# A change to a kernel

A Trainium2 kernel in raw Bass. Each change is traced through the code before it is run; then its result is given, and at the end why.

## The inputs

From the reference program:

~~~python
kernel_name = 'mk_decoder_preln_d1_seqx_r4_6eade0'
~~~

The reference program's inputs, by name, type and shape:

~~~text
x: float32 [8, 256, 256]
ctx_768: float32 [8, 77, 192]
L0_attn_w_qkv: float32 [768, 256]
L0_attn_w_proj: float32 [256, 256]
L0_attn_b_proj: float32 [256]
L0_attn_q_gamma: float32 [16]
L0_attn_q_beta: float32 [16]
L0_attn_k_gamma: float32 [16]
L0_attn_k_beta: float32 [16]
L0_xattn_Wq: float32 [256, 256]
L0_xattn_bq: float32 [256]
L0_xattn_Wk: float32 [192, 256]
L0_xattn_bk: float32 [256]
L0_xattn_Wv: float32 [192, 256]
L0_xattn_bv: float32 [256]
L0_xattn_W1: float32 [256, 512]
L0_xattn_b1: float32 [512]
L0_xattn_W2: float32 [512, 256]
L0_xattn_b2: float32 [256]
L0_ffn_wg: float32 [8, 256]
L0_ffn_w1: float32 [8, 512, 256]
L0_ffn_w3: float32 [8, 512, 256]
L0_ffn_w2: float32 [8, 256, 512]
~~~

## The kernel

This version passes the check below. Parts that the changes do not touch are left out, as marked.

~~~python
from contextlib import ExitStack
import numpy as np
import concourse.bass as bass
from concourse import mybir
from concourse.alu_op_type import AluOpType as ALU
F32, BF16, I32 = mybir.dt.float32, mybir.dt.bfloat16, mybir.dt.int32
ACT = mybir.ActivationFunctionType
X = mybir.AxisListType.X
P = 128
NB, S, D = 8, 256, 256
H, HD = 16, 16
M = 77
TEXT = 192
TT = S // P
KC = D // P
HID = 512
E = 8
TOKENS = NB * S
TERMS = 3
PRODUCTS = 6
STORED = 4
Q_STORES = ((0, 0, 3), (3, 0, 1))
K_STORES = ((0, 2, 1), (1, 0, 1), (2, 0, 2))
Q_LOADS = ((0, 0, 4), (4, 0, 2))
K_LOADS = ((0, 0, 4), (4, 2, 2))
ROWS = HD * PRODUCTS
AUG = ROWS + TERMS
# ... lines 28 to 31 left out
STORES = 16 * (len(Q_STORES) + len(K_STORES))
SELF_SCORED = (range(0, 6), range(6, 12), range(12, H), range(0))
CROSS_SCORED = (range(0, 8), range(8, H), range(0), range(0))
HEADS = [8 * c + 2 * j + half for c in range(2) for half in range(2) for j in range(4)]
# ... lines 36 to 42 left out
class Round:
    def __init__(self, own, pair=None):
        self.own, self.pair, self.side = own, pair, own % 2
    def count(self, per, more=0):
        known = per * self.own + more
        return known if self.pair is None else self.pair * (2 * per) + known
    def turns(self, per, more=0):
        known = per * (self.own // 2) + more
        return known if self.pair is None else self.pair * per + known
    def next(self):
        return Round(self.own + 1, self.pair)
    def previous(self):
        return Round(self.own - 1, self.pair)
    @property
    def first(self):
        return self.pair is None and self.own == 0
    @property
    def final(self):
        return self.pair is None and self.own == BLOCKS - 1
    def at(self, shift):
        if self.pair is None and not 0 <= self.own + shift < NB:
            return None
        return Round(self.own + shift, self.pair)
    @property
    def last_two(self):
        return self.pair is None and self.own >= BLOCKS - 2
    @property
    def last(self):
        return self.pair is None and self.own == NB - 1
def rounds(eng, body, after=0):
    for own in range(2):
        body(Round(own))
    with eng.Fori(0, (NB - 4) // 2) as pair:
        body(Round(2, pair))
        body(Round(3, pair))
    for own in range(NB - 2, NB + after):
        body(Round(own))
def blocks(eng, body, last=False):
    for own in range(3):
        body(Round(own))
    with eng.Fori(0, (BLOCKS - 3) // 2 - last) as pair:
        body(Round(3, pair))
        body(Round(4, pair))
# ... lines 86 to 91 left out
def decoder_layer(nc, t, out):
    ctx = ExitStack()
    with ctx:
# ... lines 95 to 98 left out
        qk_terms = nc.dram_tensor("qk_terms", [NB, 2, STORED, D, S], BF16, kind="Internal").ap()
        x1_dram = nc.dram_tensor("x1_dram", [NB, P, TT, D], F32, kind="Internal").ap()
        q2_terms = nc.dram_tensor("q2_terms", [NB, STORED, D, S], BF16, kind="Internal").ap()
        k2_terms = nc.dram_tensor("k2_terms", [NB, STORED, D, M], BF16, kind="Internal").ap()
        v2_dram = nc.dram_tensor("v2_dram", [NB, M, H * 2 * HD], F32, kind="Internal").ap()
# ... lines 104 to 114 left out
        xnT = [carve(KC * S).rearrange("p (k s) -> p k s", k=KC) for _ in range(2)]
# ... lines 116 to 119 left out
        terms = [carve(TT * TERMS * D).bitcast(BF16).rearrange("p (t a c) -> p t a c", t=TT, a=TERMS)
                 for _ in range(2)]
        qkT = [carve(2 * TERMS * KC * S // 2).bitcast(BF16).rearrange("p (q a c s) -> p q a c s", q=2, a=TERMS, s=S)
# ... lines 123 to 128 left out
        vpad = [carve(TT * H * 2 * HD).rearrange("p (t h d) -> p t h d", t=TT, h=H) for _ in range(2)]
        tables = carve(3 * TT * 2 * HD).rearrange("p (a t q d) -> p a t q d", a=3, t=TT, q=2)
        affine = carve(4 * 2 * HD).rearrange("p (a q d) -> p a q d", a=4, q=2)
        angles = carve(2 * TT * HD).rearrange("p (a t d) -> p a t d", a=2, t=TT)
# ... lines 133 to 136 left out
        qst = [sb(f"qst{i}", [P, H, S], BF16) for i in range(2)]
        kst = [sb(f"kst{i}", [P, H, S], BF16) for i in range(2)]
        k2st = [sb(f"k2st{i}", [P, H, M], BF16) for i in range(2)]
        v2pad = [sb(f"v2pad{i}", [P, 1, H, 2 * HD]) for i in range(2)]
        probs = sb("probs", [P, 2, GROUP, 2 * S])
        x_all = probs[:, :, :, :].rearrange("p a b c -> p (a b c)").rearrange("p (t c) -> p t c", c=D)
        k2f = qst[0][:, :, :].rearrange("p h s -> p (h s)").bitcast(F32)[:, 0:KC * NB * M]
        k2parts = qst[1][:, :, :].rearrange("p h s -> p (h s)")[:, 0:TERMS * KC * NB * M].rearrange(
            "p (a c b m) -> p a c b m", a=TERMS, c=KC, b=NB)
# ... lines 146 to 154 left out
        onesrow = sb("onesrow", [P, 2, 2 * HD])
# ... lines 156 to 162 left out
        xn2T = sb("xn2T", [P, KC, S])
        q2both = sb("q2both", [P, 2 * KC, S])
        q2f, q2rest = q2both[:, 0:KC, :], q2both[:, KC:, :]
        hidT = q2both[:, :, :]
        q2T = [sb(f"q2T{i}", [P, TERMS, KC, S], BF16) for i in range(2)]
        attnT = sb("attnT", [P, 2, S])
        recip = sb("recip", [P, 2, S])
        maxes = sb("maxes", [P, H, TT])
        mrest = sb("mrest", [P, TT, H])
        mterms = sb("mterms", [P, TT, P // H, H], BF16)
        mT = sb("mT", [TERMS * H, S], BF16)
# ... lines 174 to 209 left out
        flat_k = [q[:, :, :].rearrange("p h s -> p (h s)").bitcast(F32) for q in kst]
# ... lines 211 to 227 left out
        s_ones = sem("s_ones")
        s_tab = sem("s_tab")
        s_k2ps, s_k2f, s_k2t, s_k2st = sem("s_k2ps"), sem("s_k2f"), sem("s_k2t"), sem("s_k2st")
# ... lines 231 to 240 left out
        def attention_sems(tag):
            return {n: sem(f"{tag}_{n}") for n in (
                "sq", "max", "mterms", "mTps", "mT", "st", "exp", "av", "attn", "vpad")} | {
                "aug": [sem(f"{tag}_aug{i}") for i in range(2)],
                "stack": [[sem(f"{tag}_stack{i}{half}") for half in range(2)] for i in range(2)]}
        def last_scored(scored):
            return max(g for g in range(GROUPS) if len(scored[g]))
        A = attention_sems("a")
# ... lines 249 to 302 left out
        def norm_into(dst, src):
            for tt in range(TT):
                last = nc.vector.tensor_scalar(dst[:, tt, 0:D], src[:, tt, :], stats[:, tt, 0:1],
                                               rstd[:, tt:tt + 1], ALU.subtract, ALU.mult)
            return last
        def pe_score(pe, A, r, slot, keys, kstk):
            h = HEADS[slot]
            if slot % HALF == 0:
                pe.wait_ge(A["stack"][r.side][slot // HALF], r.turns(LOADS, LOADS))
            if slot == 0:
                wait(pe, A["mT"], r.count(1))
            wait(pe, A["max"], r.count(H, slot - 1))
            for qt in range(TT):
                last = nc.tensor.matmul(bank[slot % 2][:, qt * keys:(qt + 1) * keys],
                                        qst[r.side][0:ROWS, h, qt * P:(qt + 1) * P],
                                        kstk[r.side][0:ROWS, h, :], start=True, stop=True)
            last.then_inc(A["sq"], 1)
        def dve_max(dve, A, r, slot, keys):
            dve.wait_ge(A["sq"], r.count(H, slot + 1))
            if slot == 0:
                wait(dve, A["mterms"], r.count(1))
            nc.vector.tensor_reduce(maxes[:, HEADS[slot], :],
                                    bank[slot % 2][:, 0:TT * keys].rearrange("p (t k) -> p t k", t=TT),
                                    axis=X, op=ALU.max).then_inc(A["max"], 1)
        def dve_split_max(dve, A, r):
            dve.drain()
            wait(dve, A["mTps"], r.count(1))
            nc.vector.tensor_scalar(mrest[:], maxes[:, :, :].rearrange("p h t -> p t h"), -1.0, None, ALU.mult)
            for a in range(TERMS):
                dve.drain()
                last = nc.vector.tensor_copy(mterms[:, :, a, :], mrest[:])
                if a < TERMS - 1:
                    dve.drain()
                    nc.vector.tensor_tensor(mrest[:], mrest[:], mterms[:, :, a, :], ALU.subtract)
            last.then_inc(A["mterms"], 1)
        def pe_max_rows(pe, A, r):
            pe.wait_ge(A["mterms"], r.count(1, 1))
            for qt in range(TT):
                last = nc.tensor.transpose(bank16[0][:, qt * P:(qt + 1) * P],
                                           mterms[:, qt, :, :].rearrange("p a h -> p (a h)"), ident[:])
            last.then_inc(A["mTps"], 1)
        def act_max_rows(act, A, r):
            act.wait_ge(A["mTps"], r.count(1, 1))
            if not (r.pair is None and r.own == 0):
                act.wait_ge(A["aug"][1 - r.side], r.previous().turns(16 * TERMS, 16 * TERMS))
            nc.scalar.copy(mT[:], bank16[0][0:TERMS * H, 0:S]).then_inc(A["mT"], 1)
        def sp_max_rows(sp, A, r):
            sp.wait_ge(A["mT"], r.count(1, 1))
            for a in range(TERMS):
                sp.dma_start(qst[r.side][ROWS + a:ROWS + a + 1, :, :], mT[a * H:(a + 1) * H, :]
                             ).then_inc(A["aug"][r.side], 16)
        def store_parts(sp, dst, parts, stores, done):
            for group, part, n in stores:
                sp.dma_start(dst[group:group + n].rearrange("a (c p) s -> p a c s", p=P),
                             parts[:, part:part + n]).then_inc(done, 16)
        def load_half(sp, A, r, half, q_dram, k_dram, kstk):
            wait(sp, A["st"], r.count(H, (half + 1) * HALF - 2 * H))
            for stk, terms_dram, loads in ((qst, q_dram, Q_LOADS), (kstk, k_dram, K_LOADS)):
                for to, at, n in loads:
                    src = terms_dram[at:at + n].rearrange("a (d h) s -> (a d) h s", h=H)
                    sp.dma_start(stk[r.side][to * HD:(to + n) * HD, half * HALF:(half + 1) * HALF, :],
                                 src[:, half * HALF:(half + 1) * HALF, :]).then_inc(A["stack"][r.side][half], 16)
        def pe_exponents(pe, A, r, slots, keys, kstk):
            tiles, size = (keys + P - 1) // P, min(P, keys)
            for slot in slots:
                if slot == 0:
                    pe.wait_ge(A["aug"][r.side], r.turns(16 * TERMS, 16 * TERMS))
                wait(pe, A["exp"], r.count(H, slot - 1))
                for kt in range(tiles):
                    last = nc.tensor.matmul(bank[2 + slot % 2][0:size, kt * S:(kt + 1) * S],
                                            kstk[r.side][0:AUG, HEADS[slot], kt * P:kt * P + size],
                                            qst[r.side][0:AUG, HEADS[slot], :], start=True, stop=True)
                last.then_inc(A["st"], 1)
        def act_exp(act, A, r, slots, keys):
            tiles, size = (keys + P - 1) // P, min(P, keys)
            for slot in slots:
                g = slot // GROUP
                if slot % GROUP == 0:
                    wait(act, A["av"], r.count(GROUPS, g - 1))
                act.wait_ge(A["st"], r.count(H, slot + 1))
                nc.scalar.activation(probs[0:size, g % 2, slot % GROUP, 0:tiles * S],
                                     bank[2 + slot % 2][0:size, 0:tiles * S], ACT.Exp).then_inc(A["exp"], 1)
        def pe_values(pe, A, r, g, kind, keys, vp):
            tiles, size = (keys + P - 1) // P, min(P, keys)
            chunk, half = g // 2, g % 2
            if kind == 0:
                pe.wait_ge(A["exp"], r.count(H, (g + 1) * GROUP))
                if half == 0:
                    wait(pe, A["attn"], r.count(2, chunk - 1))
            for kt in range(tiles):
                for j in range(GROUP):
                    lhs = (vp[r.side][0:size, kt, HEADS[g * GROUP + j], :] if kind == 0
                           else onesrow[0:size, half, :])
                    last = nc.tensor.matmul(
                        bank[4 + chunk][32 * j:32 * j + 32, kind * S:(kind + 1) * S], lhs,
                        probs[0:size, g % 2, j, kt * S:(kt + 1) * S],
                        start=(kind == 0 and half == 0 and kt == 0),
                        stop=(half == 1 and kt == tiles - 1),
# ... lines 401 to 403 left out
        def pe_round(pe, A, r, scored, keys, kstk, vp, values_ready, early, late):
            for g in range(GROUPS):
# ... lines 406 to 410 left out
                for slot in scores[0:2]:
                    pe_score(pe, A, r.at(1), slot, keys, kstk)
                if g == last_scored(scored) + 1 and r.at(0) and r.at(1):
                    pe_max_rows(pe, A, r.at(1))
# ... lines 415 to 421 left out
                for slot in scores[2:]:
                    pe_score(pe, A, r.at(1), slot, keys, kstk)
# ... lines 424 to 426 left out
        def act_round(act, A, r, scored, keys, late):
            for g in range(GROUPS):
                if r.at(0):
                    act_exp(act, A, r, range(g * GROUP, g * GROUP + 2), keys)
                    if g == last_scored(scored) + 1 and r.at(1):
                        act_max_rows(act, A, r.at(1))
                    act_exp(act, A, r, range(g * GROUP + 2, (g + 1) * GROUP), keys)
                late(r, g)
        def dve_round(dve, A, r, scored, keys, next_done, late):
            for g in range(GROUPS):
                if r.at(0) and r.at(1):
                    for slot in scored[g]:
                        dve_max(dve, A, r.at(1), slot, keys)
                    if g == last_scored(scored):
                        dve_split_max(dve, A, r.at(1))
# ... lines 442 to 446 left out
        def dve_attn(dve, A, r, chunk, next_done):
            dve.wait_ge(A["av"], r.count(GROUPS, 2 * chunk + 2))
            if chunk == 0:
                wait(dve, next_done, r.count(1))
            nc.vector.reciprocal(recip[:, chunk, :], bank[4 + chunk][:, S:])
            dve.drain()
            nc.vector.tensor_tensor(attnT[:, chunk, :], bank[4 + chunk][:, 0:S], recip[:, chunk, :], ALU.mult
                                    ).then_inc(A["attn"], 1)
        @block.sync
        def _(sp):
            for name, tile in context:
                sp.dma_start(tile, t[name]).then_inc(loaded_ctx, 16)
            sp.dma_start(x_all[:, 0:2 * TT, :], t["x"][:, 0:2 * TT, :]).then_inc(x_first, 16)
# ... lines 460 to 491 stand in the diff
            rounds(sp, project)
            def residual(r):
                wait(sp, a_x1, r.count(1, -1))
                sp.dma_start(resid[r.side][:], t["x"][:, bass.ds(r.count(TT), TT), :]
                             ).then_inc(a_res[r.side], 16)
            def load_expert(e):
                sp.dma_start(moe[:, bass.ds(e, 1), :], t["moe"][:, bass.ds(e, 1), :]).then_inc(c_moe, 16)
            def store_residual(r):
                sp.wait_ge(a_x1, r.count(1, 1))
                sp.dma_start(x1_dram[r.count(1)], x_new[r.side][:]).then_inc(a_x1st[r.side], 16)
# ... lines 502 to 508 stand in the diff
            def self_round(r):
                if r.at(0) and r.at(1):
                    load(r.at(1), 1)
                if r.at(0):
                    residual(r)
                if r.pair is not None:
                    load_expert(r.count(1, -2))
                if r.at(-1):
                    store_residual(r.at(-1))
                if r.at(0) and r.at(2):
                    load(r.at(2), 0)
                if r.at(0) and r.at(1):
                    sp_max_rows(sp, A, r.at(1))
                if r.at(-2):
                    store_queries(r.at(-2))
            rounds(sp, self_round)
            def load(r, half):
                load_half(sp, C, r, half, q2_terms[r.count(1)], k2_terms[r.count(1)], k2st)
# ... lines 527 to 534 left out
            sp_max_rows(sp, C, Round(0))
# ... lines 536 to 548 left out
            def store_out(r):
                sp.wait_ge(c_x2, r.count(1, 1))
                sp.dma_start(out[bass.ds(r.count(S), S), :].rearrange("(t p) c -> p t c", p=P),
                             x_new[r.side][:]).then_inc(c_out[r.side], 16)
            def cross_round(r):
# ... lines 554 to 557 left out
                if r.pair is not None:
# ... lines 559 to 563 left out
                if r.at(0) and r.at(1):
                    sp_max_rows(sp, C, r.at(1))
            rounds(sp, cross_round, after=2)
# ... lines 567 to 569 left out
                at = sp.value_load(filled_i[0:1, e:e + 1], min_val=e * REGION, max_val=e * REGION + TOKENS)
                sp.dma_start(routed[bass.ds(at, P), :], padding[:]).then_inc(m_pad, 16)
            sp.wait_ge(m_pad, 16 * (E + 1))
            for i in range(2):
                sp.wait_ge(c_scatter[i], 16 * 2 * TT * NB // 2)
            sp.wait_ge(m_table, 1)
            def block_rows(r):
                at = sp.value_load(block_i[0:1, 0, bass.ds(r.count(1), 1)], min_val=0, max_val=SPARE)
                wait(sp, m_gate, r.count(1, -1))
                wait(sp, m_xTps, r.count(1, -1))
                sp.dma_start(xs[r.side], routed[bass.ds(at, P), :]).then_inc(m_xs[r.side], 16)
            blocks(sp, block_rows)
        @block.gpsimd
        def _(pool):
# ... lines 584 to 589 stand in the diff
                    pool.wait_ge(p_n, r.count(TT, tt + 1))
                    src = normed[:, tt, :].rearrange("p (q d h) -> p q d h", q=2, h=H)
                    dst = rotated[:, tt, :].rearrange("p (q d h) -> p q d h", q=2, h=H)
                    for lo, hi in ((0, HD // 2), (HD // 2, 0)):
                        turn = tables[:, 1, tt, :, lo:lo + HD // 2].unsqueeze(3).broadcast_to([P, 2, HD // 2, H])
                        nc.gpsimd.tensor_tensor(dst[:, :, lo:lo + HD // 2, :], src[:, :, hi:hi + HD // 2, :],
                                                turn, ALU.mult)
# ... lines 597 to 626 stand in the diff
                src = values[:, bass.ds(r.count(TT), TT), :].rearrange("p t (h two d) -> p t h two d", two=2, d=HD)
                dst = vpad[r.side].rearrange("p t (h two) d -> p t h two d", two=2)
                for half in range(2):
                    last = nc.gpsimd.tensor_copy(dst[:, :, :, half, half * HD:(half + 1) * HD],
                                                 src[:, :, :, half, :])
                last.then_inc(A["vpad"], 1)
            def self_round(r):
                if r.at(0) and r.at(1):
                    spread_values(r.at(1))
                if r.at(0):
                    pool.wait_ge(a_res[r.side], r.turns(16, 16))
                    nc.gpsimd.tensor_tensor(resid[r.side][:], resid[r.side][:],
                                            bias_p[:, :].unsqueeze(1).broadcast_to([P, TT, D]),
# ... lines 640 to 645 left out
            rounds(pool, self_round, after=1)
# ... lines 647 to 671 left out
            rounds(pool, cross_round, after=2)
            for i in range(2):
                pool.wait_ge(c_out[i], 16 * NB // 2)
            def add_rows(r):
                wait(pool, m_added, r.count(16))
                pool.wait_ge(m_res, r.count(1, 1))
                nc.gpsimd.tensor_tensor(tokens[:], tokens_of[:, bass.ds(r.count(1), 1)],
                                        onesrow[:, 0, HD:HD + 1].bitcast(I32), ALU.add)
# ... lines 680 to 687 left out
        def _(act):
            for i in range(4):
                act.wait_ge(s_k2ps, i + 1)
                nc.scalar.copy(k2f[:, i * (NB * M // 2):(i + 1) * (NB * M // 2)],
                               bank[2 + i % 2][:, 0:NB * M // 2]).then_inc(s_k2f, 1)
# ... lines 693 to 715 left out
            for b in range(NB):
# ... lines 717 to 719 left out
                src = bank[2 + b % 2][0:M, 0:D].rearrange("p (h two d) -> p h two d", two=2, d=HD)
                dst = v2pad[b % 2][0:M, 0, :, :].rearrange("p (h two) d -> p h two d", two=2)
                for half in range(2):
                    last = nc.scalar.copy(dst[:, :, half, half * HD:(half + 1) * HD], src[:, :, half, :])
                last.then_inc(s_v2, 1)
            def project(r):
                if r.at(0):
                    act.wait_ge(p_sum, r.count(1, 1))
                    nc.scalar.activation(spread, spread, ACT.Sqrt).then_inc(p_root, 1)
                if r.at(0) and r.at(1):
                    squares(r.at(1))
                if r.at(0) and r.at(2):
                    evacuate_xT(r.at(2))
                if r.at(-1):
                    r = r.at(-1)
                    wait(act, p_store[r.side], r.turns(STORES))
                    for i in range(2 * TT):
                        tt, qk = i // 2, i % 2
                        act.wait_ge(p_qTps, r.count(2 * TT, i + 1))
                        nc.scalar.copy(
# ... lines 740 to 746 stand in the diff
                    act.wait_ge(a_q2ps, r.count(1, 1))
                    wait(act, a_q2t, r.count(1))
                    for c in range(KC):
                        last = nc.scalar.activation(q2f[:, c, :], bank[6][:, c * S:(c + 1) * S], ACT.Identity,
                                                    bias=bias_q[:, c:c + 1], scale=HD ** -0.5)
                    last.then_inc(a_q2f, 1)
                if g == 3 and r.at(-1):
                    r = r.at(-1)
# ... lines 755 to 761 stand in the diff
                    r = r.at(-2)
                    act.wait_ge(c_xTps, r.count(1, 1))
                    wait(act, c_logit, r.count(1))
                    nc.scalar.copy(xn2T[:], bank[7][:, :].rearrange("p (k s) -> p k s", k=KC)).then_inc(c_xT, 1)
                if g == 1 and r.at(-1):
                    r = r.at(-1)
                    act.wait_ge(c_h, r.count(1, 1))
                    wait(act, c_y, r.count(1))
                    for c in range(HID // P):
                        last = nc.scalar.activation(hidT[:, c, :], bank[6 + c // 2][:, (c % 2) * S:(c % 2 + 1) * S],
                                                    ACT.Relu, bias=bias_1[:, c:c + 1])
                    last.then_inc(c_hT, 1)
                if g == 2 and r.at(-2):
# ... lines 775 to 778 left out
            act_max_rows(act, C, Round(0))
            rounds(act, lambda r: act_round(act, C, r, CROSS_SCORED, M, late), after=2)
# ... lines 781 to 804 left out
        def _(dve):
            def row_variance(tiles):
                for first in range(tiles.start, tiles.stop, 4 * TT):
                    group = range(first, min(first + 4 * TT, tiles.stop))
                    for i, tile in enumerate(group):
                        nc.vector.bn_stats(row_moments[:, i, :], x_all[:, tile, :])
                    dve.drain()
                    for i, tile in enumerate(group):
# ... lines 813 to 815 left out
            def norm_rows(r):
                rows = x_all[:, bass.ds(r.count(TT), TT), :]
                wait(dve, p_xTps, r.count(1, -1))
                for tt in range(TT):
                    last = nc.vector.tensor_scalar(xn[r.side][:, tt, :], rows[:, tt, :],
                                                   row_stats[:, bass.ds(r.count(TT, tt), 1), 0],
                                                   row_rstd[:, bass.ds(r.count(TT, tt), 1)], ALU.subtract, ALU.mult)
# ... lines 823 to 831 left out
            nc.vector.tensor_scalar(wmean, wmean, 1.0 / HD, None, ALU.mult)
            dve.drain()
            for k in range(KC):
                w = wqkv[:, k, 0:2 * D].rearrange("p (q d h) -> p q d h", q=2, h=H)
                mean = wmean[:, k, :].rearrange("p (q h) -> p q h", q=2).unsqueeze(2).broadcast_to([P, 2, HD, H])
                last = nc.vector.tensor_tensor(w, w, mean, ALU.subtract)
            last.then_inc(s_tab, 1)
            dve.drain()
            for tt in range(TT):
                cos = angles[:, 0, tt, :].unsqueeze(1).broadcast_to([P, 2, HD])
                sin = angles[:, 1, tt, :].unsqueeze(1).broadcast_to([P, 2, HD])
# ... lines 843 to 852 left out
            for a in range(3):
                last = nc.vector.tensor_scalar(tables[:, a, :, 0, :], tables[:, a, :, 0, :], HD ** -0.5, None,
# ... lines 855 to 866 left out
            def project(r):
                here, before = r.at(0), r.at(-1)
                if here:
                    for tt in range(TT):
                        dve.wait_ge(p_sq, r.count(TT, tt + 1))
                        nc.vector.tensor_reduce(spread[:, tt * 2 * H:(tt + 1) * 2 * H].rearrange("p (q h) -> p q h", q=2),
                                                square[:, tt, :].rearrange("p (q d h) -> p q h d", q=2, h=H),
                                                axis=X, op=ALU.add)
                    dve.drain()
                    nc.vector.tensor_scalar(spread, spread, 1.0 / HD, 1e-6, ALU.mult, ALU.add).then_inc(p_sum, 1)
                if here and r.at(2):
                    norm_rows(r.at(2))
                if before:
                    parts = terms[before.side]
                    dve.drain()
                    dve.wait_ge(p_rot, before.count(TT, TT))
                    nc.vector.tensor_tensor(direct, direct, rotated, ALU.add)
                    dve.drain()
                    wait(dve, p_qTps, before.count(2 * TT, -2 * TT))
                    nc.vector.tensor_copy(parts[:, :, 0, :], direct)
                if here:
                    dve.wait_ge(p_root, r.count(1, 3))
                    nc.vector.reciprocal(spread, spread)
                if before:
                    dve.drain()
                    nc.vector.tensor_tensor(direct, direct, parts[:, :, 0, :], ALU.subtract)
                    dve.drain()
                    nc.vector.tensor_copy(parts[:, :, 1, :], direct)
                    dve.drain()
                    nc.vector.tensor_tensor(parts[:, :, 2, :], direct, parts[:, :, 1, :], ALU.subtract
                                            ).then_inc(p_terms, 1)
                if here:
                    dve.drain()
                    for tt in range(TT):
                        inverse = spread[:, tt * 2 * H:(tt + 1) * 2 * H].rearrange("p (q h) -> p q h", q=2)
                        nc.vector.tensor_tensor(normed[:, tt, :].rearrange("p (q d h) -> p q d h", q=2, h=H),
                                                bank[QK_BANKS[r.side][tt]][:, :].rearrange("p (q d h) -> p q d h",
                                                                                           q=2, h=H),
                                                inverse.unsqueeze(2).broadcast_to([P, 2, HD, H]), ALU.mult
                                                ).then_inc(p_n, 1)
                    dve.drain()
                    for tt in range(TT):
                        nc.vector.tensor_tensor(
# ... lines 910 to 916 stand in the diff
                parts = q2T[r.side]
                nc.vector.tensor_copy(parts[:, 0, :, :], q2f)
                dve.drain()
                nc.vector.tensor_tensor(q2rest, q2f, parts[:, 0, :, :], ALU.subtract)
                dve.drain()
                nc.vector.tensor_copy(parts[:, 1, :, :], q2rest)
# ... lines 923 to 931 stand in the diff
                if g == 1 and r.at(-1):
                    r = r.at(-1)
                    dve.wait_ge(a_proj, r.count(1, 1))
                    dve.wait_ge(a_resb, r.count(1, 1))
                    wait(dve, a_x1st[r.side], r.turns(16))
                    nc.vector.tensor_tensor(x_new[r.side][:], bank[6][:, :].rearrange("p (t c) -> p t c", t=TT),
                                            resid[r.side][:], ALU.add).then_inc(a_x1, 1)
                    dve.drain()
                    moments_of(dve, x_new[r.side], 1e-5).then_inc(a_var, 1)
                elif g == 2:
                    if r.at(-1):
                        dve.wait_ge(a_rstd, r.at(-1).count(1, 1))
                        wait(dve, a_xTps, r.at(-1).count(1))
# ... lines 945 to 947 left out
            def self_round(r):
                dve_round(dve, A, r, SELF_SCORED, S, a_proj, late)
            rounds(dve, self_round, after=1)
            for slot in range(H):
                dve_max(dve, C, Round(0), slot, M)
            dve_split_max(dve, C, Round(0))
            self_round(Round(NB + 1))
            def choose(r):
# ... lines 956 to 976 left out
                nc.vector.tensor_tensor(gap[:], best[1][:], best[0][:], ALU.subtract).then_inc(c_gap, 1)
# ... lines 978 to 1027 left out
            rounds(dve, lambda r: dve_round(dve, C, r, CROSS_SCORED, M, c_h, late), after=2)
            dve.drain()
            nc.vector.tensor_copy(filled_i[:], filled[:]).then_inc(m_filled, 1)
            nc.vector.tensor_tensor(step_f[:], filled[:], region_at[:], ALU.subtract)
# ... lines 1032 to 1048 left out
            nc.vector.tensor_tensor(of_block, past[:, :, 0:E], past[:, :, 1:], ALU.subtract)
# ... lines 1050 to 1100 left out
        def _(pe):
            pe.wait_ge(loaded_ctx, 16 * len(context))
            for i in range(4):
                c, half = i // 2, i % 2
                if i >= 2:
                    pe.wait_ge(s_k2f, i - 1)
                for k in range(KC):
                    last = nc.tensor.matmul(bank[2 + i % 2][:, 0:NB * M // 2], wk[:, k, c * P:(c + 1) * P],
                                            ctxT[:, k, half * (NB * M // 2):(half + 1) * (NB * M // 2)],
                                            start=(k == 0), stop=(k == KC - 1))
                last.then_inc(s_k2ps, 1)
            def turn_rows(r):
                pe.wait_ge(p_xn, r.count(1, 1))
                wait(pe, p_xT, r.count(1))
                for tt in range(TT):
                    for k in range(KC):
                        last = nc.tensor.transpose(bank[6][:, k * S + tt * P:k * S + (tt + 1) * P],
# ... lines 1118 to 1137 left out
            pe.wait_ge(s_k2f, 4)
# ... lines 1139 to 1146 left out
            def project(r):
                if r.at(0) and r.at(1):
                    multiply(r.at(1))
                if r.at(0) and r.at(2):
                    turn_rows(r.at(2))
                if r.at(-1):
                    r = r.at(-1)
                    pe.wait_ge(p_terms, r.count(1, 1))
                    for i in range(2 * TT):
                        tt, qk = i // 2, i % 2
                        wait(pe, p_qT, r.count(2 * TT, i - 1))
                        for a in range(TERMS):
                            for c in range(KC):
                                n = a * KC + c
                                last = nc.tensor.transpose(
# ... lines 1162 to 1172 stand in the diff
            def late(r, g):
                if g == 0 and r.at(-2):
                    r = r.at(-2)
                    pe.wait_ge(a_xT, r.count(1, 1))
                    pe.wait_ge(a_x1, r.count(1, 1))
                    for c in range(KC):
                        for k in range(KC):
                            last = nc.tensor.matmul(bank[6][:, c * S:(c + 1) * S], wq[:, k, c * P:(c + 1) * P],
                                                    xn2T[:, k, :], start=(k == 0), stop=(k == KC - 1))
                    last.then_inc(a_q2ps, 1)
                if g == 1 and r.at(-1):
                    r = r.at(-1)
                    pe.wait_ge(A["attn"], r.count(2, 2))
                    wait(pe, a_q2f, r.count(1))
                    for tt in range(TT):
                        for c in range(KC):
                            last = nc.tensor.matmul(bank[6][:, tt * D:(tt + 1) * D], attnT[:, c, tt * P:(tt + 1) * P],
                                                    wp[:, c, :], start=(c == 0), stop=(c == KC - 1))
                    last.then_inc(a_proj, 1)
                if g == 3 and r.at(-1):
                    r = r.at(-1)
                    pe.wait_ge(a_xn, r.count(1, 1))
                    wait(pe, a_xT, r.count(1))
                    for tt in range(TT):
                        for k in range(KC):
                            last = nc.tensor.transpose(bank[7][:, k * S + tt * P:k * S + (tt + 1) * P],
                                                       xn2[:, tt, k * P:(k + 1) * P], identf[:])
# ... lines 1200 to 1208 stand in the diff
            pe.wait_ge(A["max"], H * NB)
            pe.wait_ge(A["mT"], NB)
            for slot in range(H):
                pe_score(pe, C, Round(0), slot, M, k2st)
            self_round(Round(NB + 1))
            pe_max_rows(pe, C, Round(0))
            pe.wait_ge(A["exp"], H * NB)
            pe.wait_ge(a_q2f, NB)
            pe.wait_ge(loaded2, 16 * len(later))
            def early(r, g):
                if g == 1 and r.at(-2):
                    route(r.at(-2))
                if g == 3 and r.at(-2):
                    rank(r.at(-2))
            def late(r, g):
                if g == 0 and r.at(-2):
                    r = r.at(-2)
                    pe.wait_ge(c_xn, r.count(1, 1))
                    for tt in range(TT):
                        for k in range(KC):
                            last = nc.tensor.transpose(bank[7][:, k * S + tt * P:k * S + (tt + 1) * P],
                                                       rows3[r.side][:, tt, k * P:(k + 1) * P], identf[:])
                    last.then_inc(c_xTps, 1)
                if g == 1 and r.at(-1):
# ... lines 1233 to 1236 left out
                    for c in range(HID // P):
                        for k in range(KC):
                            last = nc.tensor.matmul(bank[6 + c // 2][:, (c % 2) * S:(c % 2 + 1) * S],
# ... lines 1240 to 1268 left out
            rounds(pe, lambda r: pe_round(pe, C, r, CROSS_SCORED, M, k2st, v2pad, values_ready, early, late), after=2)
# ... lines 1270 to 1324 left out
def layouts(x, ctx, w):
# ... lines 1326 to 1329 left out
    swap = np.r_[HD // 2:HD, 0:HD // 2]
    freq = 1.0 / np.float32(10000.0) ** (np.arange(HD // 2, dtype=np.float32) / np.float32(HD // 2))
    emb = np.outer(np.arange(S, dtype=np.float32), freq.astype(np.float32)).astype(np.float32)
    emb = np.concatenate([emb, emb], -1)
    sign = np.where(np.arange(HD) < HD // 2, -1.0, 1.0)
    cos = np.cos(emb).astype(np.float32).reshape(TT, P, HD).transpose(1, 0, 2)
    sin = (np.sin(emb) * sign).astype(np.float32).reshape(TT, P, HD).transpose(1, 0, 2)
    by_channel = np.arange(D).reshape(H, HD).T.reshape(-1)
# ... lines 1338 to 1380 left out
def kernel(**inputs):
# ... lines 1382 to 1387 left out
    tiles = {k: nc.dram_tensor("in_" + k, a.shape, mybir.dt.from_np(a.dtype), kind="ExternalInput").ap()
# ... lines 1389 to 1392 left out
    return result.results[0]["out"].reshape(NB, S, D)
~~~

## The check

Each version is built for the chip and then run in the instruction-level simulator with its race detector on. The run must end, and the outputs must be finite and agree with the reference within bounds. A version can fail by a data race, a semaphore race, a deadlock, NaN or inf, wrong values, a read of memory that it has not written, or a refusal by the build. The simulator fills memory that was never written with NaN and refuses most reads of bytes that still belong to an earlier tile.

## Change 1, to the kernel above

~~~diff
--- before.py
+++ after.py
@@ -460,32 +460,32 @@
             for name, tile in weights:
                 sp.dma_start(tile, t[name]).then_inc(loaded, 16)
             sp.dma_start(x_all[:, 2 * TT:, :], t["x"][:, 2 * TT:, :]).then_inc(x_rest, 16)
+            sp.wait_ge(s_k2t, 1)
+            for a in range(TERMS):
+                for c in range(KC):
+                    for group, part, n in K_STORES:
+                        if part <= a < part + n:
+                            sp.dma_start(
+                                k2_terms[:, group + a - part, c * P:(c + 1) * P, :].rearrange("b p m -> p b m"),
+                                k2parts[:, a, c, :, :]).then_inc(s_k2st, 16)
             for b in range(NB):
                 sp.wait_ge(s_v2, b + 1)
                 sp.dma_start(v2_dram[b], v2pad[b % 2][0:M, 0, :, :].rearrange("p h d -> p (h d)")
                              ).then_inc(s_v2st[b % 2], 16)
             for name, tile in later:
                 sp.dma_start(tile, t[name]).then_inc(loaded2, 16)
-            def store_context_keys():
-                sp.wait_ge(s_k2t, 1)
-                for a in range(TERMS):
-                    for c in range(KC):
-                        for group, part, n in K_STORES:
-                            if part <= a < part + n:
-                                sp.dma_start(
-                                    k2_terms[:, group + a - part, c * P:(c + 1) * P, :].rearrange("b p m -> p b m"),
-                                    k2parts[:, a, c, :, :]).then_inc(s_k2st, 16)
             def load(r, half):
                 load_half(sp, A, r, half, qk_terms[r.count(1)][0], qk_terms[r.count(1)][1], kst)
             def project(r):
-                if r.last:
-                    store_context_keys()
+                if r.pair is None and r.own == NB - 2:
                     sp.wait_ge(s_k2st, 16 * STORED * KC)
                     sp.wait_ge(p_store[0], STORES)
                     load(Round(0), 0)
                     load(Round(0), 1)
                     sp.wait_ge(p_store[1], STORES)
                     load(Round(1), 0)
+                if r.last:
+                    sp_max_rows(sp, A, Round(0))
                 sp.wait_ge(p_qT, r.count(2 * TT, 2 * TT))
                 for qk, stores in enumerate((Q_STORES, K_STORES)):
                     store_parts(sp, qk_terms[r.count(1)][qk], qkT[r.side][:, qk], stores, p_store[r.side])
@@ -502,7 +502,6 @@
             def store_queries(r):
                 sp.wait_ge(a_q2t, r.count(1, 1))
                 store_parts(sp, q2_terms[r.count(1)], q2T[r.side], Q_STORES, a_q2st[r.side])
-            sp_max_rows(sp, A, Round(0))
             for i in range(2):
                 sp.wait_ge(p_store[i], STORES * NB // 2)
             sp.wait_ge(p_vsb, NB)
@@ -584,6 +583,25 @@
             for tile in v2pad:
                 last = nc.gpsimd.memset(tile[:], 0.0)
             last.then_inc(s_zero, 1)
+            for tile in (vpad[0], vpad[1], onesrow[:], mterms[:]):
+                nc.gpsimd.memset(tile, 0.0)
+            for half in range(2):
+                pool.drain()
+                nc.gpsimd.memset(onesrow[:, half, half * HD:(half + 1) * HD], 1.0)
+            for stk in kst + k2st:
+                pool.drain()
+                last = nc.gpsimd.memset(stk[ROWS:AUG, :, :], 1.0)
+            last.then_inc(s_ones, 1)
+            pool.drain()
+            pool.wait_ge(s_k2f, 4)
+            flat = k2parts.rearrange("p a c b m -> p a (c b m)")
+            for a in range(TERMS):
+                last = nc.gpsimd.tensor_copy(flat[:, a, :], k2f)
+                if a < TERMS - 1:
+                    pool.drain()
+                    nc.gpsimd.tensor_tensor(k2f, k2f, flat[:, a, :], ALU.subtract)
+                    pool.drain()
+            last.then_inc(s_k2t, 1)
             def rotate(r):
                 wait(pool, p_terms, r.count(1))
                 for tt in range(TT):
@@ -597,30 +615,8 @@
                     pool.drain()
                     shift = tables[:, 2, tt, :, :].unsqueeze(3).broadcast_to([P, 2, HD, H])
                     nc.gpsimd.tensor_tensor(dst, dst, shift, ALU.add).then_inc(p_rot, 1)
-                steps = {0: 0, 1: 1, NB - 2: 2}
-                if r.pair is None and r.own in steps:
-                    a = steps[r.own]
-                    flat = k2parts.rearrange("p a c b m -> p a (c b m)")
-                    pool.drain()
-                    last = nc.gpsimd.tensor_copy(flat[:, a, :], k2f)
-                    if a < TERMS - 1:
-                        pool.drain()
-                        nc.gpsimd.tensor_tensor(k2f, k2f, flat[:, a, :], ALU.subtract)
-                    else:
-                        last.then_inc(s_k2t, 1)
             pool.wait_ge(s_tab, 2)
-            pool.wait_ge(s_k2f, 4)
             rounds(pool, rotate)
-            for tile in (vpad[0], vpad[1], onesrow[:], mterms[:]):
-                nc.gpsimd.memset(tile, 0.0)
-            for half in range(2):
-                pool.drain()
-                nc.gpsimd.memset(onesrow[:, half, half * HD:(half + 1) * HD], 1.0)
-            for stk in kst + k2st:
-                pool.drain()
-                last = nc.gpsimd.memset(stk[ROWS:AUG, :, :], 1.0)
-            last.then_inc(s_ones, 1)
-            pool.drain()
             def spread_values(r):
                 pool.wait_ge(p_vsb, r.count(1, 1))
                 wait(pool, A["av"], r.count(GROUPS, -GROUPS))
@@ -740,7 +736,9 @@
                             qkT[r.side][:, qk, :, :, tt * P:(tt + 1) * P],
                             bank16[2 + i % 2][:, 0:TERMS * KC * P].rearrange("p (a c s) -> p a c s", a=TERMS, s=P)
                         ).then_inc(p_qT, 1)
-            rounds(act, project, after=1)
+            rounds(act, project)
+            act_max_rows(act, A, Round(0))
+            project(Round(NB))
             def late(r, g):
                 if g == 0 and r.at(-2):
                     r = r.at(-2)
@@ -755,7 +753,6 @@
                     act.wait_ge(a_xTps, r.count(1, 1))
                     wait(act, a_q2ps, r.count(1))
                     nc.scalar.copy(xn2T[:], bank[7][:, :].rearrange("p (k s) -> p k s", k=KC)).then_inc(a_xT, 1)
-            act_max_rows(act, A, Round(0))
             rounds(act, lambda r: act_round(act, A, r, SELF_SCORED, S, late), after=2)
             def late(r, g):
                 if g == 0 and r.at(-2):
@@ -910,7 +907,12 @@
                             direct[:, tt, :].rearrange("p (q d h) -> p q d h", q=2, h=H),
                             normed[:, tt, :].rearrange("p (q d h) -> p q d h", q=2, h=H),
                             tables[:, 0, tt, :, :].unsqueeze(3).broadcast_to([P, 2, HD, H]), ALU.mult)
-            rounds(dve, project, after=1)
+            rounds(dve, project)
+            dve.wait_ge(s_ones, 1)
+            for slot in range(H):
+                dve_max(dve, A, Round(0), slot, S)
+            dve_split_max(dve, A, Round(0))
+            project(Round(NB))
             def split_queries(r):
                 dve.wait_ge(a_q2f, r.count(1, 1))
                 wait(dve, a_q2st[r.side], r.turns(16 * len(Q_STORES)))
@@ -923,9 +925,6 @@
                 dve.drain()
                 nc.vector.tensor_tensor(parts[:, 2, :, :], q2rest, parts[:, 1, :, :],
                                         ALU.subtract).then_inc(a_q2t, 1)
-            for slot in range(H):
-                dve_max(dve, A, Round(0), slot, S)
-            dve_split_max(dve, A, Round(0))
             dve.wait_ge(loaded2, 16 * len(later))
             nc.vector.tensor_scalar(bias_q[:], bias_q[:], HD ** -0.5, None, ALU.mult)
             def late(r, g):
@@ -1162,11 +1161,15 @@
                                     bank16[2 + i % 2][:, n * P:(n + 1) * P],
                                     terms[r.side][:, tt, a, qk * D + c * P:qk * D + (c + 1) * P], ident[:])
                         last.then_inc(p_qTps, 1)
-            rounds(pe, project, after=1)
+            rounds(pe, project)
             pe.wait_ge(p_n, TT * NB)
+            pe.wait_ge(s_ones, 1)
+            for slot in range(H):
+                pe_score(pe, A, Round(0), slot, S, kst)
+            pe_max_rows(pe, A, Round(0))
+            project(Round(NB))
             pe.wait_ge(p_qT, 2 * TT * NB)
             pe.wait_ge(p_vsb, NB)
-            pe.wait_ge(s_ones, 1)
             pe.wait_ge(loaded2, 16 * len(later))
             def early(r, g):
                 pass
@@ -1200,9 +1203,6 @@
                     last.then_inc(a_xTps, 1)
             def values_ready(r):
                 pe.wait_ge(A["vpad"], r.count(1, 1))
-            for slot in range(H):
-                pe_score(pe, A, Round(0), slot, S, kst)
-            pe_max_rows(pe, A, Round(0))
             def self_round(r):
                 pe_round(pe, A, r, SELF_SCORED, S, kst, vpad, values_ready, early, late)
             rounds(pe, self_round, after=1)
~~~

### Trace

1. The hunks in order.
 - SP: the `k2_terms` stores move ahead of the `v2_dram` stores. `load(Round(0), 0)`, `load(Round(0), 1)` and `load(Round(1), 0)` move from own 7 to own 6. `sp_max_rows(sp, A, Round(0))` moves into own 7, before its `p_qT` wait.
 - Pool: memsets of `vpad`, `onesrow`, `mterms`, `kst`, `k2st` and the whole split of `k2f` into `k2parts` move before `rotate`.
 - ACT: `act_max_rows` of Round(0) goes between project 7 and project 8.
 - DVE: Round(0) maxima and `dve_split_max` go between project 7 and 8, with a new `s_ones` wait.
 - PE: scores and max rows of Round(0) go there too. The `p_qT` and `p_vsb` waits now follow them.

2. Context split. ACT raises `s_k2f` to 4; Pool does `pool.wait_ge(s_k2f, 4)`, then copy a=0, drain, subtract, drain, copy a=1, drain, subtract, drain, copy a=2 with `s_k2t` 1. Is any copy ahead of a subtraction it needs? Each pair has a drain between, and the last copy follows a drain that also retires parts 0 and 1. The third part needs no subtraction. PE reaches `s_k2ps` 4 with only `loaded_ctx` and `s_k2f` 1 and 2, and ACT's copies need only `s_k2ps`, so nothing in this chain depends on SP's later queue.

3. Store count. For a=0 groups 1 and 2 match, for a=1 group 2's second member (group+a-part=3), for a=2 group 0. That is 4 stores per c, 8 in all, so `s_k2st` ends at 128 = 16*STORED*KC. SP waits for `s_k2t` before the v2 stores. Can that hold back something Pool needs? All `weights` and the rest of x are issued before it, and Pool's split needs neither v2 nor `later`. No cycle.

4. Aliases of `qst`. `k2f` lies in `qst[0]`, `k2parts` in `qst[1]`. At own 6, `load(Round(0), 0)` writes `qst[0]` partitions 0 to 95. Pool's last read of `k2f` is before `s_k2t`, already waited for by SP. PE and ACT's `k2f` work precedes `s_k2f` 4. `load(Round(1), 0)` writes `qst[1]` after `s_k2st` 128, when all reads of `k2parts` have landed. The Trainium skill's DMA page says only the full count means landed; the wait is for the full count.

5. `p_store` at own 6. STORES = 16*5 = 80. Issued by then: rounds 0, 2, 4 on side 0 and 1, 3, 5 on side 1. Could 80 be met by a mixture of rounds 0 and 2? ACT waits `p_store[r.side]` for `r.turns(STORES)` before the copies of round 2, so SP's `p_qT` wait for round 2 follows 80 having been reached. The mixture is excluded. Side 1 is the same with rounds 1 and 3.

6. Order of SP at own 6 and 7. Own 6: loads, then `p_qT` >= 28. ACT produces counts 25 to 28 in project 7, inside `rounds`. They need DVE's `p_terms` 7 and PE's project 7, both before the new Round(0) work. `p_store[0]` >= 240 for r=6 needs rounds 0, 2, 4: issued. Own 7: `sp_max_rows` waits `A["mT"]` >= 1, then `p_qT` >= 32.

7. Is there a cycle at own 7? `mT` comes from ACT after project 7, waiting `mTps` 1. PE gives it after `mterms` 1. DVE gives that after 16 `sq`. PE's scores need `stack[0][0]` and `stack[0][1]`, issued by SP at own 6, plus `p_n` 16 and `s_ones`. DVE's `p_n` 15 and 16 are in project 7. Pool raises `s_ones` before any rotate. Nothing that produces `mT` waits for the round 7 stores or `p_qT` 32. Then DVE project 8 gets `p_rot` 16 from Pool, PE gets `p_terms` 8, ACT gives `p_qT` 29 to 32, SP stores. The chain terminates.

8. PSUM. Scores write `bank[0]` and `bank[1]`; `pe_max_rows` writes `bank16[0]`. `QK_BANKS` is left out, but `pe.wait_ge(p_n, TT * NB)` stays in front, and `p_n` follows `p_sq`, so the DVE and ACT reads of the projection are over. The direct wait for the v evacuation, `p_vsb`, now comes after the scores. Could v stand in bank 0 or 1? Bank 6 turns x, banks 2 and 3 turn q and k, and four [P, 512] fp32 results fill four banks; that arrangement would leave one for v. The deciding constant is left out; no printed line puts v in bank 0 or 1.

9. Score handshakes. Slot 2 waits `A["max"]` 1 before reusing `bank[0]`; slot 15 waits 14. `pe_max_rows` writes `bank16[0]` after `mterms`, which follows all 16 maxima. ACT reads it after `mTps`. Project 8 uses banks 2 and 3 only; PE still waits `p_qT` 32 before exponents take them. Round(1)'s scores wait for `A["mT"]` 1 at slot 0.

10. Pool memsets moved forward. `kst[96:99]` is outside the load's rows 0 to 95, so no load overwrites the ones. `flat_k` is an F32 view of `kst`. Is there something living there during the prologue? Its uses, lines 211 to 227, are left out; the names could be routing scratch for the cross phase, when `kst` is idle, or projection weights. If projection inputs lived there, these unguarded memsets would race with their DMAs. No printed line shows that. `onesrow`, `mterms` and `k2st` are their own `sb` tensors; `vpad` is carved separately after `qkT`, and is next written by `spread_values` later on Pool.

11. Loads one round earlier against possible readers of `kst`. SP entered own 6 after `p_qT` 24, produced from PE project 6 transposes, which stand behind `multiply(7)`. Matmuls complete in program order by the TensorE page, so even an aliased projection operand would already have been consumed by the loads' time.

12. `mterms`: the memset precedes `s_ones`, which DVE now awaits before `dve_split_max`. Columns a=3 to 7 are zero, the transpose of all 128 columns reads only written bytes. `mT` is DMAed to `qst[0]` 96 to 98, formerly `k2f` space, free by step 4. ACT's later overwrite of `mT` waits for `aug[0]` 48. Project 8 has `r.at(0)` None, so only the round 7 half runs, on `direct`, `rotated`, `terms`, untouched by the maxima.

13. Weighing. Counts, aliases and waits all close on the printed lines. The riskiest new access is the early unguarded memset of `kst[ROWS:AUG]`, whose possible tenants are unprinted; next the load into `qst`, closed by `sp.wait_ge(s_k2st, 16 * STORED * KC)`. The forecast is a pass, with the hidden `flat_k` use as the residual risk of a data race.

Verdict before the run: it passes the check (chance of passing: 70 in 100).

### Result

The version passed the check.

## Why change 1 passed

A near version failed with a data race:

~~~text
RaceCondition: Serialization hazard (Pool instruction with Q7 core 0 writing SBUF partitions 96-111 then Pool instruction with Q7 core 6 writing SBUF partitions 96-111): the earlier instruction is Pool instruction #16 and engine Pool is only synchronized with Pool instructions through #15 when the current instruction issues; two Q7 cores both reading, or both writing, the same 16 SBUF partitions at the same time can corrupt data and hang the Pool engine (seen on trn2 hardware). Make the Pool engine wait for the earlier instruction's completion before it issues the current one.
Earlier instruction:
[cut]
~~~

From that version to this one:

~~~diff
--- before.py
+++ after.py
@@ -593,4 +593,5 @@
                 last = nc.gpsimd.memset(stk[ROWS:AUG, :, :], 1.0)
             last.then_inc(s_ones, 1)
+            pool.drain()
             pool.wait_ge(s_k2f, 4)
             flat = k2parts.rearrange("p a c b m -> p a (c b m)")
~~~

The easiest place to break is on Pool. The memsets of `stk[ROWS:AUG, :, :]` start at partition ROWS = 16*6 = 96, so Q7 core 0 writes partitions 96-111 there. The first split copy, `nc.gpsimd.tensor_copy(flat[:, a, :], k2f)`, starts at partition 0, so core 6 writes 96-111. The tensors differ, but the cores' partitions overlap.

The change puts these two next to each other. `pool.drain()` after `last.then_inc(s_ones, 1)` separates them. The near version differs only by that line, and its message names core 0 then core 6 writing 96-111, with Pool synchronized only through #15 while #16 was outstanding. The last `k2st` memset and the first copy are the likely pair; the operands are cut from the message. `pool.wait_ge(s_k2f, 4)` waits for ACT's copies, not for Pool's memset.

The deciding rule, from the message, is that two cores may not both write the same 16 partitions at once. The Trainium skill's GPSIMD page supports it: consecutive Pool instructions are no barrier between cores. In the kernel before the change, the same drain stood between the memsets and `spread_values`, and the split ran inside `rotate`, behind its own `pool.drain()`. Inside the memset loops, each `stk` memset also has a drain before it.

On a chip. No chip run of this version is shown, and a pass in the simulator leaves that open.

The trace in hindsight. The forecast was right, but the trace never reached the risk that the near run exposes. Step 2 checked the drains inside the split and step 10 the memsets' buffers; neither compared the cores of the last memset (start 96) and the first copy (start 0), or cited the drain between them.

Step 13 is false: "Counts, aliases and waits all close on the printed lines". Step 8 left the banks of v open and step 10 left the uses of `flat_k` open. Both rested on left-out lines, and step 8 guessed at a bank arrangement. The pass shows that the checker found no conflict from either; the hidden lines remain unread. The store count of 8, the 128, 80 and 240 recount correctly.

To carry over. When Pool work is moved so that an instruction starting at partition 96 is followed by one starting at partition 0, map each operand's cores from its own start and find between them a Pool drain or a Pool wait that covers the earlier instruction's completion, even if the tensors differ; a wait on another engine's semaphore that does not cover it, like `s_k2f` here, does not do this.
